# A change to a kernel

A Trainium2 kernel in raw Bass. Each change is traced through the code before it is run; then its result is given, and at the end why.

## The inputs

From the reference program:

~~~python
kernel_name = 'mk_decoder_preln_d1_seqx_r2_84d666'
~~~

The reference program's inputs, by name, type and shape:

~~~text
x: float32 [16, 100, 512]
ctx_1024: float32 [16, 722, 512]
L0_attn_WQ: float32 [512, 2048]
L0_attn_bQ: float32 [2048]
L0_attn_WK: float32 [512, 512]
L0_attn_bK: float32 [512]
L0_attn_WV: float32 [512, 2048]
L0_attn_bV: float32 [2048]
L0_attn_WO: float32 [512, 512]
L0_attn_bO: float32 [512]
L0_attn_sink_scalars: float32 [64]
L0_attn_v_nulls: float32 [64, 32]
L0_xattn_Wq: float32 [512, 512]
L0_xattn_bq: float32 [512]
L0_xattn_Wk: float32 [512, 512]
L0_xattn_bk: float32 [512]
L0_xattn_Wv: float32 [512, 512]
L0_xattn_bv: float32 [512]
L0_xattn_Wo: float32 [512, 512]
L0_xattn_bo: float32 [512]
L0_ffn_w_freq_real: float32 [512, 512]
L0_ffn_w_freq_imag: float32 [512, 512]
L0_ffn_bias: float32 [512]
~~~

## The kernel

This version passes the check below. Parts that the changes do not touch are left out, as marked.

~~~python
from contextlib import ExitStack
import numpy as np
import concourse.bass as bass
import concourse.mybir as mybir
F32 = mybir.dt.float32
F32R = mybir.dt.float32r
ALU = mybir.AluOpType
ACT = mybir.ActivationFunctionType
AX = mybir.AxisListType
B, T, D, KV = 16, 100, 512, 722
DH, NH, NBR = 32, 16, 4
CC = D // 128
BRANCHES = [(16, 0), (128, 16), (128, 0), (256, 144)]
LIVE = [br for br, (high, low) in enumerate(BRANCHES) if low < T]
NL = len(LIVE)
# ... lines 16 to 19 left out
RMS_EPS = float(np.finfo(np.float32).eps)
REMOVED = -3.0e38
class At:
    def __init__(self, const, reg=None, factor=1):
        self.const, self.reg, self.factor = const, reg, factor
    def next(self, n=1):
        return At(self.const + n, self.reg, self.factor)
    def count(self, per, k):
        n = self.const * per + k
        return n if self.reg is None else self.reg * (self.factor * per) + n
def need(eng, sem, value):
    if not isinstance(value, int) or value > 0:
        eng.wait_ge(sem, value)
# ... lines 33 to 36 left out
        self.eng, self.sem, self.n = eng, sem, 0
# ... lines 38 to 56 left out
def spectral_program(nc, A, M):
    FOLDS = ("pp", "mp", "pm", "mm")
    even, pairs, odd = slice(0, D // 2 + 1), slice(1, D // 2), slice(D // 2 + 1, D)
    with ExitStack() as ctx:
        sb = lambda n, s, d=F32: ctx.enter_context(nc.sbuf_tensor("sp_" + n, s, d))
        sem = lambda n: ctx.enter_context(nc.semaphore("sp_" + n))
        W = {n: sb("W" + n, [128, CC, D]) for n in FOLDS}
        Y = W["pp"]
        G, X = sb("G", [128, CC, D]), sb("X", [128, CC, D])
# ... lines 66 to 121 left out
def self_program(nc, A, x1_dram):
    NQ = NL * D
    NQK = NQ + D
# ... lines 125 to 129 left out
    RING = NH * NL * T // D
    SV = 2
    with ExitStack() as ctx:
        sb = lambda n, s, d=F32: ctx.enter_context(nc.sbuf_tensor("sa_" + n, s, d))
        ps = lambda n, s: ctx.enter_context(nc.psum_tensor("sa_" + n, s, F32))
        sem = lambda n: ctx.enter_context(nc.semaphore("sa_" + n))
# ... lines 136 to 139 left out
        ident = sb("ident", [128, 128])
        cos, sin = sb("cos", [T, DH // 2]), sb("sin", [T, DH // 2])
        bias_qk, bias_o = sb("bias_qk", [T, NQK]), sb("bias_o", [T, D])
        bv3, vn3, es3, k3, r3, cb = (sb(n, [128, CC]) for n in ("bv3", "vn3", "es3", "k3", "r3", "cb"))
        bvl = sb("bvl", [128, NL, CC])
        xin, xn, xres, x1 = (sb(n, [T, D]) for n in ("xin", "xn", "xres", "x1"))
        stats, mv, rstd = sb("stats", [T, 6]), sb("mv", [T, 2]), sb("rstd", [T, 1])
        xT = sb("xT", [128, CC, T])
# ... lines 148 to 157 left out
        ctxT = rb[:, 0, :].rearrange("p (c q) -> p c q", c=CC)
# ... lines 159 to 176 left out
        pick_ready, y_mm, x1_ready = sem("pick_ready"), sem("y_mm"), sem("x1_ready")
        piece = lambda n: slice(D * n, D * n + D)
# ... lines 179 to 214 left out
        def batch_of(dram, b, n):
            i = b.const + n if b.reg is None else b.reg + (b.const + n)
            return dram[bass.ds(i, 1)].rearrange("o t d -> (o t) d")
# ... lines 218 to 236 left out
        def _(pool):
# ... lines 238 to 249 left out
            def body(b, cur, prev, nxt):
# ... lines 251 to 257 left out
                for g in range(QB + 1):
                    if cur and g < NH // 4:
                        pool.wait_ge(e_ready, b.count(NH, 4 * g + 4))
                        order.mark(pool.tensor_tensor(step[:, :], minus_half[0:1, 0:1], minus_half[0:1, 0:1], ALU.mult))
                        for br in LIVE:
# ... lines 263 to 265 left out
                            for base, sign in windows:
                                order.after(order.n)
                                ins = pool.affine_select(
# ... lines 269 to 333 left out
        def _(dve):
            for u, (_, _, high, low, c, to) in enumerate(UNITS):
                dve.wait_ge(hi_made, u + 1)
                dve.tensor_tensor(low[:, c, to], stage[u % RING], high[:, c, to].bitcast(F32),
                                  ALU.subtract).then_inc(lo_made, 1)
# ... lines 339 to 341 left out
            dve.tensor_tensor(V[0:1, :, :].rearrange("p n d -> p (n d)"), rq[0:1, 0:NQ], qk[0:1, D:D + NQ],
                              ALU.subtract).then_inc(null_values, 1)
# ... lines 344 to 356 left out
            half = DH // 2
# ... lines 358 to 362 left out
            def body(b, cur, prev, nxt):
# ... lines 364 to 367 left out
                if nxt:
                    need(dve, xT_mm, b.count(1, 1))
                    dve.wait_ge(rstd_ready, bn.count(1, 1))
                    dve.tensor_scalar(xn[:, :], xin[:, :], mv[:, 0:1], rstd[:, :],
                                      ALU.subtract, ALU.mult).then_inc(xn_ready, 1)
                if cur:
                    for g in range(QC // 4):
                        dve.wait_ge(hT_hi, b.count(QC // 4, g + 1))
                        dve.tensor_tensor(qkTl[:, 4 * g:4 * g + 4, :], heads(pp[:, qk_bank(g), 0:4 * T], 4),
                                          qkTh[:, 4 * g:4 * g + 4, :].bitcast(F32), ALU.subtract).then_inc(hT_lo, 1)
                if prev:
                    need(dve, x1_out, b.count(16, -16))
                    dve.wait_ge(xres_ready, b.count(1, 0))
                    dve.wait_ge(y_mm, b.count(1, 0))
                    dve.tensor_tensor(x1[:, :], pw[0:T, :], xres[:, :], ALU.add).then_inc(x1_ready, 1)
                if nxt:
                    dve.wait_ge(xT_hi, bn.count(1, 1))
                    dve.tensor_copy(xT[:, :, :], heads(pt[:, 0:CC * T], CC)).then_inc(xT_copy, 1)
                    dve.wait_ge(xT_copy, bn.count(1, 1))
                    dve.tensor_tensor(xTl[:, :, :], xT[:, :, :], xTh[:, :, :].bitcast(F32), ALU.subtract).then_inc(xT_lo, 1)
                    for n in range(QB + 1):
                        if n < QB:
                            dve.wait_ge(qk_mm, bn.count(QB, n + 1))
                            dve.tensor_tensor(qk[:, D * n:D * n + D], pp[0:T, qk_bank(n), :],
                                              bias_qk[:, D * n:D * n + D], ALU.add).then_inc(qk_ready, 1)
                        if n:
                            part = ss[:, NH * (n - 1):NH * n]
                            dve.wait_ge(sq_ready, bn.count(QB, n))
                            ins = dve.tensor_reduce(part, rq3[:, NH * (n - 1):NH * n, :], AX.X, ALU.add)
                            if n <= NL:
                                then(ins)
                                ins = dve.tensor_scalar(part, part, 1.0 / DH, RMS_EPS, ALU.mult, ALU.add)
                            ins.then_inc(ss_ready, 1)
                    need(dve, v3_mm, b.count(1, 1))
                    dve.tensor_reduce(xsum[:, :], xT[:, :, :], AX.X, ALU.add).then_inc(sum_ready, 1)
# ... lines 403 to 405 left out
                if nxt:
# ... lines 407 to 413 left out
                    dve.tensor_tensor(second, second, t3, ALU.add).then_inc(roped, 1)
                if cur:
# ... lines 416 to 418 left out
                    dve.tensor_tensor(out3[:, :], out3[:, :], cb[:, :], ALU.add).then_inc(out3_ready, 1)
                    dve.wait_ge(num_mm, b.count(HK, HK))
                    for n in range(NL):
                        dve.wait_ge(rb_ready, b.count(NL, n + 1))
                        dve.tensor_tensor(rb[:, n, :], pq[:, n, 0:CC * T], rb[:, n, :], ALU.mult).then_inc(num_used, 1)
# ... lines 424 to 429 left out
                    dve.tensor_tensor(rb[:, 0, :], rb[:, 0, :], rb[:, 2, :], ALU.add).then_inc(ctx_ready, 1)
# ... lines 431 to 433 left out
        def _(pe):
            pe.wait_ge(lo_made, CC * QB)
            def body(b, cur, prev, nxt):
# ... lines 437 to 476 left out
                if prev:
# ... lines 478 to 481 left out
                    last.then_inc(y_mm, 1)
# ... lines 483 to 545 left out
class Tile:
    REST = 4 * T - 3 * 128
    def __init__(self, i):
        self.i = i
        self.rest = i == 12
        self.g, self.t = divmod(i, 3)
        self.rows = 4 * self.REST if self.rest else 128
# ... lines 553 to 563 left out
def cross_program(nc, A, M, x1_dram, out_dram):
    NT = 13
    STEPS = [[Tile(i) for i in range(NT)][2 * s:2 * s + 2] for s in range(7)]
    TILES = [t for s in STEPS for t in s]
    KC = 6
    HALF = 3 * 128
# ... lines 570 to 580 stand in the diff
        ps = lambda n, s: ctx.enter_context(nc.psum_tensor("ca_" + n, s, F32))
        sem = lambda n: ctx.enter_context(nc.semaphore("ca_" + n))
        chunks = lambda t, n: t.rearrange("p (c d) -> p c d", c=n)
        WkH, WkL, WvH, WvL = (sb(n, [128, CC, D], F32R) for n in ("WkH", "WkL", "WvH", "WvL"))
        WqT, WoT = sb("WqT", [128, CC, D]), sb("WoT", [128, CC, D])
        ident = sb("ident", [128, 128])
        tail_keys = sb("tail_keys", [128, 1])
        bq, bk, bv = (sb(n, [128, CC]) for n in ("bq", "bk", "bv"))
        bias_o, bias_f = sb("bias_o", [T, D]), sb("bias_f", [T, D])
        minus_half, minus_one = sb("minus_half", [T, 1]), sb("minus_one", [128, 1])
        raw = sb("raw", [128, 2, HALF])
        cH, cL = sb("cH", [128, CC, HALF], F32R), sb("cL", [128, CC, HALF], F32R)
        K32 = sb("K32", [128, HALF])
        KH = [sb(f"KH{p}", [128, CC, KV], F32R) for p in range(2)]
        KL = [sb(f"KL{p}", [128, CC, KV], F32R) for p in range(2)]
        V = [sb(f"V{p}", [128, KC, D]) for p in range(2)]
# ... lines 597 to 611 stand in the diff
        pO, pF, pX = ps("pO", [128, 512]), ps("pF", [128, 2, 512]), ps("pX", [128, 512])
        scores = pS[:, SPLIT:SPLIT + KV]
        NUM, DEN = 0, 2 * T
        GROUPS = 5
# ... lines 616 to 619 left out
        ctx_in, x_in, x2_free = sem("ctx_in"), sem("x_in"), sem("x2_free")
        ctx_hi, ctx_lo = sem("ctx_hi"), sem("ctx_lo")
        kv_mm, kv_out, k_hi, k_lo = sem("kv_mm"), sem("kv_out"), sem("k_hi"), sem("k_lo")
        var1_ready, rstd1_ready, xn1_ready, x1T_mm, x1T_ready = (
# ... lines 624 to 630 stand in the diff
        picked, f_ready, z_ready, rz_ready, p_ready = (sem(n) for n in ("picked", "f_ready", "z_ready", "rz_ready", "p_ready"))
        pt_mm, pt_ready, o_mm, o_kept, ot_ready = (
            sem(n) for n in ("pt_mm", "pt_ready", "o_mm", "o_kept", "ot_ready"))
        y_mm, x2_ready, x2f_ready, f_mm, out_ready = (sem(n) for n in ("y_mm", "x2_ready", "x2f_ready", "f_mm", "out_ready"))
        SETUP = [(WqT[:, :, :], A["WqT"].rearrange("(c p) o -> p c o", p=128)),
                 (WoT[:, :, :], A["WoT"].rearrange("(c p) o -> p c o", p=128)),
                 (ident[:, :], A["ident"]), (tail_keys[:, :], A["tail_keys"]),
                 (bq[:, :], A["xbq"]), (bk[:, :], A["xbk"]), (bv[:, :], A["xbv"]),
                 (bias_o[:, :], A["xbo"][0:1, :].broadcast_to((T, D))),
                 (bias_f[:, :], A["ffn_bias"][0:1, :].broadcast_to((T, D)))]
# ... lines 641 to 646 stand in the diff
            return b.next(-1), ({0: 10, 1: 11, 2: 12, 3: 9}[t.i] if n == 4 else NT - n + t.i)
        def each_batch(eng, body):
            body(At(-1), 1, tiles=False, prev=False, nxt=True)
            body(At(0), 0, tiles=True, prev=False, nxt=True)
            with eng.Fori(0, (B - 2) // 2) as i:
                body(At(1, i, 2), 1, tiles=True, prev=True, nxt=True)
# ... lines 653 to 655 left out
        def batch_of(dram, b, n):
            i = b.const + n if b.reg is None else b.reg * b.factor + (b.const + n)
            return dram[bass.ds(i, 1)].rearrange("o t d -> (o t) d")
        def tiles_at(s, b, par, tiles, prev, nxt):
            nb, np_ = b.next(1), 1 - par
            pb = b.next(-1)
            cur = [(b, par, t) for t in STEPS[s]] if tiles else []
            if s:
                last = [(b, par, t) for t in STEPS[s - 1]] if tiles else []
            else:
                last = [(pb, 1 - par, t) for t in STEPS[6]] if prev else []
            if s < 6:
# ... lines 668 to 674 stand in the diff
            if t.rest:
                return GROUPS - 1
            return t.g if t.t == 2 else None
        def slices(s, part, b, par, tiles, nxt):
            if s == 0:
                return [(b, par, n) for n in PLAN[s][part]] if tiles else []
            return [(b.next(), 1 - par, n) for n in PLAN[s][part]] if nxt else []
        block = ctx.enter_context(nc.Block())
        @block.sync
        def _(sp):
            for t, a in SETUP:
                sp.dma_start(t, a).then_inc(setup_in, 16)
            for u, (w, _, _, c) in enumerate(WSPLIT):
                sp.dma_start(W[u % 4][:, 0:D] if u < 4 else S[u % 4][:, 0:D], w[128 * c:128 * c + 128, :]).then_inc(w_in, 16)
            def load_context(b, half):
                k0, kn = HALVES[half]
                i = b.const + 1 if b.reg is None else b.reg * b.factor + (b.const + 1)
                for piece in range(2):
                    need(sp, ctx_hi, b.next().count(4, 2 * half + piece))
                    need(sp, ctx_lo, b.next().count(4, 2 * half + piece))
                    src = A["ctxT"][bass.ds(i, 1), 256 * piece:256 * piece + 256, k0:k0 + kn]
                    sp.dma_start(raw[:, :, 0:kn], src.rearrange("o (c p) k -> p (o c) k", p=128)).then_inc(ctx_in, 16)
            def body(b, par, tiles, prev, nxt):
                if nxt:
# ... lines 699 to 712 stand in the diff
        @block.gpsimd
        def _(pool):
            for t in (QH[:, :, :], QL[:, :, :], RH[:, :], RL[:, :]):
                pool.memset(t.bitcast(F32), 0.0).then_inc(zeroed, 1)
# ... lines 717 to 720 left out
            def key_low(bn, pn, n):
                half, _, g = SLICES[n]
# ... lines 723 to 725 left out
                pool.tensor_tensor(KL[pn][:, g, k0:k0 + kn], K32[:, 0:kn],
                                   KH[pn][:, g, k0:k0 + kn].bitcast(F32), ALU.subtract).then_inc(k_lo, 1)
            def context_low(bn, piece):
# ... lines 729 to 731 left out
                pool.wait_ge(ctx_hi, bn.count(4, piece + 1))
                pool.tensor_tensor(cL[:, cs, 0:kn], raw[:, :, 0:kn], cH[:, cs, 0:kn].bitcast(F32),
                                   ALU.subtract).then_inc(ctx_lo, 1)
            def shifts(tb, tp, t):
                r, rows = ring(t, tp), slice(0, t.rows)
                pool.wait_ge(peaked, tb.count(NT, t.i + 1))
                settle(pool)
                pool.tensor_scalar(shift[rows, r:r + 1], top[r][rows, 0:1], -SCALE, None,
                                   ALU.mult).then_inc(shift_ready, 1)
            def weights(tb, tp, t):
# ... lines 742 to 754 stand in the diff
                    return
                if n == 0:
                    need(pool, y_mm, tb.count(1, 0))
                pool.wait_ge(o_kept, tb.count(GROUPS, n + 1))
                pool.tensor_tensor(ctxT[:, n, :], NR[:, 0, :], NR[:, 1, :], ALU.mult).then_inc(ot_ready, 1)
            def query_low(bn):
                pool.drain()
                for h in range(4):
# ... lines 763 to 765 left out
                    pool.tensor_tensor(QL[rows, :, cols], qT[rows, :, :], QH[rows, :, cols].bitcast(F32),
                                       ALU.subtract).then_inc(q_lo, 1)
                pool.wait_ge(q_hi, bn.count(5, 5))
                pool.wait_ge(q_lo, bn.count(5, 4))
                pool.tensor_tensor(chunks(RL[3 * DH:128, :], 4)[:, :, 0:REST], qT[3 * DH:128, :, T - REST:T],
                                   chunks(RH[3 * DH:128, :], 4)[:, :, 0:REST].bitcast(F32),
                                   ALU.subtract).then_inc(q_lo, 1)
                pool.wait_ge(q_lo, bn.count(5, 5))
# ... lines 774 to 780 stand in the diff
                    for x in last:
# ... lines 782 to 788 stand in the diff
                        pool.wait_ge(var2_ready, b.count(1, 0))
                        pool.tensor_tensor(rstd[:, :], mv[:, 1:2], minus_half[:, :], ALU.pow).then_inc(rstd2_ready, 1)
                    if s in (1, 4) and nxt:
                        context_low(bn, 2 * (s // 3) + 1)
                    if s == 5 and nxt:
                        query_low(bn)
# ... lines 795 to 808 stand in the diff
                order.finish()
            each_batch(pool, body)
        @block.tensor
        def _(pe):
# ... lines 813 to 819 left out
            def project(bn, pn, n):
                half, kind, k = SLICES[n]
                k0, kn = HALVES[half]
                if n % 7 == 0:
                    pe.wait_ge(ctx_lo, bn.count(4, 2 * half + 2))
                need(pe, kv_out, bn.count(NSL, n - 1))
                for c in range(CC):
                    if kind == "K":
                        cols = slice(128 * k, 128 * k + 128)
                        last = split3(pe, pF[:, n % 2, 0:kn], WkH[:, c, cols], WkL[:, c, cols],
                                      cH[:, c, 0:kn], cL[:, c, 0:kn], c == 0, c == CC - 1)
                    else:
                        keys = slice(KEY0[k] - k0, KEY0[k] - k0 + 128)
                        last = split3(pe, pF[:, n % 2, :], cH[:, c, keys], cL[:, c, keys],
                                      WvH[:, c, :], WvL[:, c, :], c == 0, c == CC - 1)
                last.then_inc(kv_mm, 1)
            def transposed(x, done):
                for c in range(CC):
                    last = pe.transpose(pX[:, T * c:T * c + T], x[:, 128 * c:128 * c + 128], ident[0:T, 0:T])
                last.then_inc(done, 1)
            def score(tb, tp, t):
                if t.i == 0 or t.rest:
                    pe.wait_ge(q_lo, tb.count(5, 5 if t.rest else 4))
                if t.t == 0 or t.rest:
                    pe.wait_ge(k_lo, tb.count(8, 5 + min(t.g, 3)))
                need(pe, s_ready, tb.count(NT, t.i))
                parts = [(slice(0, 512 - SPLIT), slice(SPLIT, 512)), (slice(512 - SPLIT, KV), slice(512, KV + SPLIT))]
                for keys, cols in parts:
                    out = pS[0:t.rows, cols]
                    if t.rest:
                        for g in range(4):
                            rows = slice(t.rows * g, t.rows * g + t.rows)
                            last = split3(pe, out, RH[:, rows], RL[:, rows], KH[tp][:, g, keys], KL[tp][:, g, keys],
                                          g == 0, g == 3)
                    else:
                        rows = slice(128 * t.t, 128 * t.t + 128)
                        last = split3(pe, out, QH[:, t.g, rows], QL[:, t.g, rows],
                                      KH[tp][:, t.g, keys], KL[tp][:, t.g, keys], True, True)
                last.then_inc(s_mm, 1)
            def weights_T(tb, tp, t):
                pe.wait_ge(p_ready, tb.count(NT, t.i + 1))
                need(pe, pt_ready, tb.count(NT, t.i))
# ... lines 862 to 871 stand in the diff
                    pe.wait_ge(kv_out, tb.count(NSL, NSL))
                if t.rest:
                    pe.wait_ge(o_kept, tb.count(GROUPS, 3))
                elif t.t == 0:
                    need(pe, o_kept, tb.count(GROUPS, max(t.g - 1, 0)))
                settle(pe)
                if t.rest:
                    n = t.rows
                    pe.matmul(pO[3 * DH:128, DEN:DEN + n], rZ[0:n, r:r + 1].broadcast_to((n, DH)), ident[0:n, 0:n],
                              start=True, stop=True)
                    for g in range(4):
                        at = NUM + REST * g
                        for k in range(KC):
                            last = pe.matmul(pO[3 * DH:128, at:at + REST], V[tp][:, k, 128 * g + 3 * DH:128 * g + 128],
                                             PT[:, k, REST * g:REST * g + REST], start=k == 0, stop=k == KC - 1)
                    last.then_inc(o_mm, 1)
                    return
                at = T * (t.g % 2)
                for _, cols, to, g, q in t.blocks():
                    pe.matmul(pO[to:to + DH, DEN + at + q.start:DEN + at + q.stop],
                              rZ[:, r:r + 1].broadcast_to((128, DH)), ident[:, cols], start=True, stop=True)
                for k in range(KC):
                    for _, cols, to, g, q in t.blocks():
                        last = pe.matmul(pO[to:to + DH, NUM + at + q.start:NUM + at + q.stop],
                                         V[tp][:, k, 128 * g + to:128 * g + to + DH], PT[:, k, cols],
                                         start=k == 0, stop=k == KC - 1)
                        if k == KC - 1:
                            last.then_inc(o_mm, 1)
# ... lines 900 to 949 stand in the diff
            for u, (_, wh, _, c) in enumerate(WSPLIT):
                src = W[u % 4] if u < 4 else S[u % 4]
                act.wait_ge(w_in, 16 * len(WSPLIT))
                act.activation(wh[:, c, :], src[:, 0:D], ACT.Copy).then_inc(w_hi, 1)
# ... lines 954 to 956 left out
            def context_high(bn, piece):
# ... lines 958 to 960 left out
                act.wait_ge(ctx_in, bn.count(64, 16 * (piece + 1)))
                act.activation(cH[:, cs, 0:kn], raw[:, :, 0:kn], ACT.Copy).then_inc(ctx_hi, 1)
            def keep(bn, pn, n):
                half, kind, k = SLICES[n]
                act.wait_ge(kv_mm, bn.count(NSL, n + 1))
                if kind == "V":
                    scale = tail_keys[:, 0:1] if k == KC - 1 else 1.0
                    act.activation(V[pn][:, k, :], pF[:, n % 2, :], ACT.Copy, scale=scale).then_inc(kv_out, 1)
                    return
                k0, kn = HALVES[half]
                i = 4 * half + k
                need(act, k_lo, bn.count(8, i))
                act.activation(K32[:, 0:kn], pF[:, n % 2, 0:kn], ACT.Identity,
                               bias=bk[:, k:k + 1]).then_inc(kv_out, 1)
                act.wait_ge(kv_out, bn.count(NSL, n + 1))
                act.activation(KH[pn][:, k, k0:k0 + kn], K32[:, 0:kn], ACT.Copy).then_inc(k_hi, 1)
            def exps_left(tb, tp, t):
                r, rows = ring(t, tp), slice(0, t.rows)
                ob, oi = before(tb, t, RING)
# ... lines 980 to 983 left out
                need(act, rz_ready, ob.count(NT, oi + 1))
                act.activation(top[r][rows, :], top[r][rows, :], ACT.Exp, bias=shift[rows, r:r + 1],
                               scale=SCALE, accum_out=Z[rows, r:r + 1]).then_inc(z_ready, 1)
            def exps(tb, tp, t):
# ... lines 988 to 1000 stand in the diff
                act.activation(PT[:, :, 0:t.rows], chunks(pT[:, 0:KC * 128], KC)[:, :, 0:t.rows],
                               ACT.Copy).then_inc(pt_ready, 1)
            def keep_output(tb, tp, t):
                n = group_of(t)
                if n is None:
                    return
                need(act, ot_ready, tb.count(GROUPS, n))
                act.wait_ge(o_mm, parts_done(tb, t))
                src = pO[:, 0:4 * T].rearrange("p (a g q) -> p a g q", a=2, g=2)[:, :, n % 2, :]
                out = NR[:, :, :]
                if t.rest:
                    src, out = (x[3 * DH:128, :, 0:4 * REST] for x in (src, out))
                act.activation(out, src, ACT.Copy).then_inc(o_kept, 1)
# ... lines 1014 to 1020 stand in the diff
                        context_high(bn, 2 * (s // 3) + 1)
                    if s == 5 and nxt:
                        need(act, s_mm, b.count(NT, NT - 1 if tiles else 0))
                        act.wait_ge(q_ready, bn.count(CC, CC))
# ... lines 1025 to 1064 stand in the diff
            order = Order(dve, dve_order)
            dve.memset(pO[:, :], 0.0).then_inc(zeroed, 1)
            dve.wait_ge(setup_in, 16 * len(SETUP))
            dve.tensor_copy(xT[:, :, :], bv[:, :].unsqueeze(2).broadcast_to((128, CC, T))).then_inc(zeroed, 1)
            for u, (_, wh, wl, c) in enumerate(WSPLIT):
                src = W[u % 4] if u < 4 else S[u % 4]
                dve.wait_ge(w_hi, u + 1)
                dve.tensor_tensor(wl[:, c, :], src[:, 0:D], wh[:, c, :].bitcast(F32), ALU.subtract).then_inc(w_lo, 1)
            dve.wait_ge(bias_mm, 1)
            dve.tensor_tensor(bias_o[:, :], pX[0:T, :], bias_o[:, :], ALU.add).then_inc(bias_ready, 1)
# ... lines 1075 to 1081 stand in the diff
                        ob, oi = before(tb, t, RING)
# ... lines 1083 to 1089 stand in the diff
                            if k:
                                if k == 1:
                                    dve.wait_ge(removed, tb.count(NT, t.i + 1))
                                    settle(dve)
# ... lines 1094 to 1096 left out
                        for tb, tp, t in cur:
                            r, rows = ring(t, tp), slice(0, t.rows)
                            eight = top[r][rows, 8 * k:8 * k + 8]
                            if k == 0:
                                ob, oi = before(tb, t, RING)
# ... lines 1102 to 1108 stand in the diff
                            if k == TOPK // 8 - 1:
# ... lines 1110 to 1128 stand in the diff
                        if k == 0 and s == 4 and prev:
                            dve.wait_ge(x1T_mm, bn.count(1, 1) if nxt else b.count(1, 1) if tiles else b.count(1, 0))
# ... lines 1131 to 1146 stand in the diff
    x1_dram = nc.dram_tensor("x1_scratch", (B, T, D), F32, kind="Internal").ap()
    self_program(nc, A, x1_dram)
    with nc.sbuf_tensor("spectral_M", [128, CC, D], F32) as M:
        spectral_program(nc, A, M)
        cross_program(nc, A, M, x1_dram, out)
# ... lines 1152 to 1198 left out
~~~

## The check

Each version is built for the chip and then run in the instruction-level simulator with its race detector on. The run must end, and the outputs must be finite and agree with the reference within bounds. A version can fail by a data race, a semaphore race, a deadlock, NaN or inf, wrong values, a read of memory that it has not written, or a refusal by the build. The simulator fills memory that was never written with NaN and refuses most reads of bytes that still belong to an earlier tile. The race detector takes semaphore waits and drains, with what follows from them, as order. Queue order serves between TensorE's matmuls and transposes, except in the row-tile case below; on another engine it does not order a compute instruction's write after an earlier compute instruction's read, whatever the distance. It also counts as data races, when nothing orders them, two engines on one PSUM bank and 32-partition quadrant, reads included; two matmuls from different row tiles of one tiling mode into one bank and quadrant; and two Pool instructions in which different Q7 cores both read or both write the same 16 partitions, the cores being counted from each operand's start partition. A wait on an engine's compute instruction covers its earlier compute instructions. Most reads of SBUF or PSUM bytes last written under another tensor's name are refused, padding included.

## Change 1, to the kernel above

~~~diff
--- before.py
+++ after.py
@@ -570,11 +570,11 @@
     HALVES = [(0, HALF), (HALF, KV - HALF)]
     KEY0 = [128 * k for k in range(KC - 1)] + [KV - 128]
     SPLIT = 150
-    RING = 4
+    RING, SLOTS = 4, 7
     SLICES = [(half, kind, n) for half in range(2) for kind, n in
               [("K", g) for g in range(4)] + [("V", 3 * half + k) for k in range(3)]]
     NSL = len(SLICES)
-    PLAN = [([12], [13]), ([], [0, 1]), ([2], [3, 4]), ([5], [6]), ([], [7, 8]), ([9], [10]), ([], [11])]
+    PLAN = [([12], [13]), ([], [0, 1]), ([2], [3]), ([4, 5], [6]), ([], [7, 8, 9]), ([10], []), ([], [11])]
     assert [n for a, b in PLAN[1:] + PLAN[:1] for n in a + b] == list(range(NSL))
     with ExitStack() as ctx:
         sb = lambda n, s, d=F32: ctx.enter_context(nc.sbuf_tensor("ca_" + n, s, d))
@@ -597,15 +597,14 @@
         QH, QL = sb("QH", [128, CC, 4 * T], F32R), sb("QL", [128, CC, 4 * T], F32R)
         REST = Tile.REST
         RH, RL = (sb(n, [128, 5 * 4 * REST], F32R) for n in ("RH", "RL"))
-        S = [sb(f"S{r}", [128, KV]) for r in range(RING)]
+        S = [sb(f"S{r}", [128, KV]) for r in range(SLOTS)]
         W = [sb(f"W{r}", [128, KV]) for r in range(RING)]
         top = [sb(f"top{r}", [128, TOPK]) for r in range(RING)]
-        shift, Z, rZ = (sb(n, [128, RING]) for n in ("shift", "Z", "rZ"))
+        shift, Z, rZ = (sb(n, [128, r]) for n, r in (("shift", RING), ("Z", RING), ("rZ", SLOTS)))
         PT = sb("PT", [128, KC, 128])
         NR = sb("NR", [128, 2, T])
         ctxT = sb("ctxT", [128, CC, T])
         xin, xn, x2 = (sb(n, [T, D]) for n in ("xin", "xn", "x2"))
-        xb = [sb(f"xb{p}", [T, D]) for p in range(2)]
         stats, mv, rstd = sb("stats", [T, 6]), sb("mv", [T, 2]), sb("rstd", [T, 1])
         xT, qT = sb("xT", [128, CC, T]), sb("qT", [128, CC, T])
         pS, pT = ps("pS", [128, 1024]), ps("pT", [128, 1024])
@@ -624,7 +623,7 @@
             sem(n) for n in ("var1_ready", "rstd1_ready", "xn1_ready", "x1T_mm", "x1T_ready"))
         var2_ready, rstd2_ready, xn2_ready, x2T_mm, x2T_ready = (
             sem(n) for n in ("var2_ready", "rstd2_ready", "xn2_ready", "x2T_mm", "x2T_ready"))
-        xb_ready = sem("xb_ready")
+        xb_in, xb_ready = sem("xb_in"), sem("xb_ready")
         q_mm, q_ready, q_hi, q_lo = sem("q_mm"), sem("q_ready"), sem("q_hi"), sem("q_lo")
         s_mm, s_ready, shift_ready, e_ready = sem("s_mm"), sem("s_ready"), sem("shift_ready"), sem("e_ready")
         peaked, removed = sem("peaked"), sem("removed")
@@ -641,6 +640,12 @@
         WSPLIT = [(A["WkT"], WkH, WkL, c) for c in range(CC)] + [(A["WvT"], WvH, WvL, c) for c in range(CC)]
         def ring(t, b_par):
             return (t.i + 2 * b_par) % RING
+        def slot(t):
+            return SLOTS - 1 if t.rest else 2 * (t.i // 2 % 3) + t.i % 2
+        def slot_before(b, t):
+            if t.rest:
+                return b.next(-1), t.i
+            return (b, t.i - 6) if t.i >= 6 else (b.next(-1), t.i + 6)
         def before(b, t, n):
             if t.i >= n:
                 return b, t.i - n
@@ -668,7 +673,11 @@
                 coming = [(b, par, t) for t in STEPS[s + 1]] if tiles else []
             else:
                 coming = [(nb, np_, t) for t in STEPS[0]] if nxt else []
-            return cur, last, coming
+            if s > 1:
+                old = [(b, par, t) for t in STEPS[s - 2]] if tiles else []
+            else:
+                old = [(pb, 1 - par, t) for t in STEPS[5 + s]] if prev else []
+            return cur, last, old, coming
         def parts_done(b, t, before=False):
             return b.count(PARTS, 2 * t.i if before else min(2 * t.i + 2, PARTS))
         def group_of(t):
@@ -699,14 +708,14 @@
                     if not tiles:
                         load_context(b, 0)
                     need(sp, xn1_ready, b.count(1, 1))
-                    need(sp, xb_ready, b.count(1, 1))
                     sp.dma_start(xin[:, :], batch_of(x1_dram, b, 1)).then_inc(x_in, 16)
                     if tiles:
                         load_context(b, 0)
+                if prev:
+                    sp.wait_ge(x2_free, b.count(16, 0))
+                    sp.dma_start(x2[:, :], batch_of(x1_dram, b, -1)).then_inc(xb_in, 16)
+                if nxt:
                     load_context(b, 1)
-                if prev:
-                    sp.wait_ge(out_ready, b.count(1, 0))
-                    sp.dma_start(batch_of(out_dram, b, -1), x2[:, :]).then_inc(x2_free, 16)
             sp.sem_inc(x2_free, 16)
             each_batch(sp, body)
             sp.wait_ge(x2_free, 16 * B + 16)
@@ -742,13 +751,14 @@
                 r, rows = ring(t, tp), slice(0, t.rows)
                 pool.wait_ge(e_ready, tb.count(NT, t.i + 1))
                 pool.wait_ge(f_ready, tb.count(NT, t.i + 1))
-                pool.tensor_tensor(S[r][rows, :], S[r][rows, :], W[r][rows, :], ALU.subtract).then_inc(p_ready, 1)
+                k = slot(t)
+                pool.tensor_tensor(S[k][rows, :], S[k][rows, :], W[r][rows, :], ALU.subtract).then_inc(p_ready, 1)
             def inverse(tb, tp, t):
-                r, rows = ring(t, tp), slice(0, t.rows)
-                ob, oi = before(tb, t, RING)
+                r, k, rows = ring(t, tp), slot(t), slice(0, t.rows)
+                ob, oi = slot_before(tb, t)
                 need(pool, o_mm, parts_done(ob, Tile(oi)))
                 pool.wait_ge(z_ready, tb.count(NT, t.i + 1))
-                pool.tensor_tensor(rZ[rows, r:r + 1], Z[rows, r:r + 1], minus_one[rows, :], ALU.pow).then_inc(rz_ready, 1)
+                pool.tensor_tensor(rZ[rows, k:k + 1], Z[rows, r:r + 1], minus_one[rows, :], ALU.pow).then_inc(rz_ready, 1)
             def place_output(tb, tp, t):
                 n = group_of(t)
                 if n is None or t.rest:
@@ -774,7 +784,7 @@
             def body(b, par, tiles, prev, nxt):
                 bn, pn = b.next(), 1 - par
                 for s in range(7):
-                    cur, last, coming = tiles_at(s, b, par, tiles, prev, nxt)
+                    cur, last, old, coming = tiles_at(s, b, par, tiles, prev, nxt)
                     first, second = (slices(s, part, b, par, tiles, nxt) for part in range(2))
                     for x in last:
                         weights(*x)
@@ -782,7 +792,7 @@
                         inverse(*x)
                     for x in cur:
                         shifts(*x)
-                    if s == 1 and nxt:
+                    if s == 0 and nxt:
                         pool.wait_ge(var1_ready, bn.count(1, 1))
                         pool.tensor_tensor(rstd[:, :], mv[:, 1:2], minus_half[:, :], ALU.pow).then_inc(rstd1_ready, 1)
                     if s == 3 and prev:
@@ -795,14 +805,14 @@
                     for x in first + second:
                         if SLICES[x[2]][1] == "K":
                             key_low(*x)
-                    for x in last:
+                    for x in old:
                         place_output(*x)
                     if s in (0, 3) and nxt:
                         context_low(bn, 2 * (s // 3))
-                    if s == 2 and nxt:
+                    if s == 1 and prev:
                         pool.wait_ge(bias_ready, 1)
-                        pool.wait_ge(xn1_ready, bn.count(1, 1))
-                        pool.tensor_tensor(xb[pn][:, :], xin[:, :], bias_o[:, :], ALU.add).then_inc(xb_ready, 1)
+                        pool.wait_ge(xb_in, b.count(16, 0))
+                        pool.tensor_tensor(x2[:, :], x2[:, :], bias_o[:, :], ALU.add).then_inc(xb_ready, 1)
                     if s == 5 and prev:
                         pool.wait_ge(xn2_ready, b.count(1, 0))
                         pool.tensor_tensor(x2[:, :], x2[:, :], bias_f[:, :], ALU.add).then_inc(x2f_ready, 1)
@@ -862,10 +872,10 @@
                 settle(pe)
                 for k in range(KC):
                     last = pe.transpose(pT[:, 128 * k:128 * k + t.rows],
-                                        S[ring(t, tp)][0:t.rows, KEY0[k]:KEY0[k] + 128], ident[0:t.rows, 0:t.rows])
+                                        S[slot(t)][0:t.rows, KEY0[k]:KEY0[k] + 128], ident[0:t.rows, 0:t.rows])
                 last.then_inc(pt_mm, 1)
             def values(tb, tp, t):
-                r = ring(t, tp)
+                r = slot(t)
                 pe.wait_ge(pt_ready, tb.count(NT, t.i + 1))
                 pe.wait_ge(rz_ready, tb.count(NT, t.i + 1))
                 if t.i == 0:
@@ -900,50 +910,48 @@
             def body(b, par, tiles, prev, nxt):
                 bn = b.next()
                 for s in range(7):
-                    cur, last, coming = tiles_at(s, b, par, tiles, prev, nxt)
+                    cur, last, old, coming = tiles_at(s, b, par, tiles, prev, nxt)
+                    if old:
+                        weights_T(*old[0])
                     if coming:
                         score(*coming[0])
                     for x in slices(s, 0, b, par, tiles, nxt):
                         project(*x)
-                    if last:
-                        weights_T(*last[0])
-                    if s == 1 and prev:
+                    if old:
+                        values(*old[0])
+                    if s == 5 and prev:
+                        pe.wait_ge(x2T_ready, b.count(1, 0))
+                        for c in range(CC):
+                            ins = pe.matmul(pX[0:T, :], xT[:, c, :], M[:, c, :], start=c == 0, stop=c == CC - 1)
+                        ins.then_inc(f_mm, 1)
+                    if s == 1 and nxt:
+                        pe.wait_ge(xn1_ready, bn.count(1, 1))
+                        transposed(xn, x1T_mm)
+                    if len(old) > 1:
+                        weights_T(*old[1])
+                    if len(coming) > 1:
+                        score(*coming[1])
+                    if s == 2 and prev:
+                        if nxt:
+                            pe.wait_ge(q_ready, bn.count(CC, CC))
                         pe.wait_ge(ot_ready, b.count(GROUPS, 0))
                         for c in range(CC):
                             ins = pe.matmul(pX[0:T, :], ctxT[:, c, :], WoT[:, c, :], start=c == 0, stop=c == CC - 1)
                         ins.then_inc(y_mm, 1)
-                    if s == 3 and nxt:
+                    for x in slices(s, 1, b, par, tiles, nxt):
+                        project(*x)
+                    if s == 1 and nxt:
                         pe.wait_ge(x1T_ready, bn.count(1, 1))
                         for o in range(CC):
                             for c in range(CC):
                                 ins = pe.matmul(pX[:, T * o:T * o + T], WqT[:, c, 128 * o:128 * o + 128], xT[:, c, :],
                                                 start=c == 0, stop=c == CC - 1)
                         ins.then_inc(q_mm, 1)
-                    if s == 5 and prev:
-                        pe.wait_ge(x2T_ready, b.count(1, 0))
-                        for c in range(CC):
-                            ins = pe.matmul(pX[0:T, :], xT[:, c, :], M[:, c, :], start=c == 0, stop=c == CC - 1)
-                        ins.then_inc(f_mm, 1)
-                    if last:
-                        values(*last[0])
-                    if len(coming) > 1:
-                        score(*coming[1])
-                    if len(last) > 1:
-                        weights_T(*last[1])
-                    for x in slices(s, 1, b, par, tiles, nxt):
-                        project(*x)
-                    if s == 2 and nxt:
-                        if prev:
-                            pe.wait_ge(x2_ready, b.count(1, 0))
-                        pe.wait_ge(xn1_ready, bn.count(1, 1))
-                        transposed(xn, x1T_mm)
                     if s == 4 and prev:
-                        if nxt:
-                            pe.wait_ge(q_ready, bn.count(CC, CC))
                         pe.wait_ge(xn2_ready, b.count(1, 0))
                         transposed(xn, x2T_mm)
-                    if len(last) > 1:
-                        values(*last[1])
+                    if len(old) > 1:
+                        values(*old[1])
             each_batch(pe, body)
         @block.scalar
         def _(act):
@@ -988,13 +996,13 @@
                 r, rows = ring(t, tp), slice(0, t.rows)
                 act.wait_ge(removed, tb.count(NT, t.i + 1))
                 act.wait_ge(shift_ready, tb.count(NT, t.i + 1))
-                act.activation(S[r][rows, :], S[r][rows, :], ACT.Exp, bias=shift[rows, r:r + 1],
+                act.activation(S[slot(t)][rows, :], S[slot(t)][rows, :], ACT.Exp, bias=shift[rows, r:r + 1],
                                scale=SCALE).then_inc(e_ready, 1)
             def keep_scores(tb, tp, t):
-                ob, oi = before(tb, t, RING)
+                ob, oi = slot_before(tb, t)
                 need(act, pt_mm, ob.count(NT, oi + 1))
                 act.wait_ge(s_mm, tb.count(NT, t.i + 1))
-                act.activation(S[ring(t, tp)][0:t.rows, :], scores[0:t.rows, :], ACT.Copy).then_inc(s_ready, 1)
+                act.activation(S[slot(t)][0:t.rows, :], scores[0:t.rows, :], ACT.Copy).then_inc(s_ready, 1)
             def keep_weights_T(tb, tp, t):
                 need(act, o_mm, parts_done(tb, t, before=True))
                 act.wait_ge(pt_mm, tb.count(NT, t.i + 1))
@@ -1014,7 +1022,9 @@
             def body(b, par, tiles, prev, nxt):
                 bn, pn = b.next(), 1 - par
                 for s in range(7):
-                    cur, last, coming = tiles_at(s, b, par, tiles, prev, nxt)
+                    cur, last, old, coming = tiles_at(s, b, par, tiles, prev, nxt)
+                    if old:
+                        keep_weights_T(*old[0])
                     for x in last:
                         exps_left(*x)
                     if s in (1, 4) and nxt:
@@ -1025,40 +1035,42 @@
                         for h in range(4):
                             rows = slice(DH * h, DH * h + DH)
                             act.activation(QH[rows, :, T * h:T * h + T], qT[rows, :, :], ACT.Copy).then_inc(q_hi, 1)
+                    if coming:
+                        keep_scores(*coming[0])
+                    if s == 5 and nxt:
                         need(act, s_mm, b.count(NT, NT if tiles else 0))
                         act.activation(chunks(RH[3 * DH:128, :], 4)[:, :, 0:REST], qT[3 * DH:128, :, T - REST:T],
                                        ACT.Copy).then_inc(q_hi, 1)
                     for x in slices(s, 0, b, par, tiles, nxt):
                         keep(*x)
-                    if last:
-                        keep_weights_T(*last[0])
-                    if coming:
-                        keep_scores(*coming[0])
-                    if last:
-                        keep_output(*last[0])
-                    if len(last) > 1:
-                        keep_weights_T(*last[1])
+                    if old:
+                        keep_output(*old[0])
+                    if s == 1 and nxt:
+                        act.wait_ge(x1T_mm, bn.count(1, 1))
+                        act.activation(xT[:, :, :], chunks(pX[:, 0:CC * T], CC), ACT.Copy).then_inc(x1T_ready, 1)
+                    if len(old) > 1:
+                        keep_weights_T(*old[1])
                     if len(coming) > 1:
                         keep_scores(*coming[1])
-                    if s == 3 and nxt:
+                    for x in cur:
+                        exps(*x)
+                    for x in slices(s, 1, b, par, tiles, nxt):
+                        keep(*x)
+                    if s == 1 and nxt:
                         act.wait_ge(q_mm, bn.count(1, 1))
                         for c in range(CC):
                             act.activation(qT[:, c, :], pX[:, T * c:T * c + T], ACT.Identity,
                                            bias=bq[:, c:c + 1]).then_inc(q_ready, 1)
-                    for x in slices(s, 1, b, par, tiles, nxt):
-                        keep(*x)
-                    if s == 2 and nxt:
-                        act.wait_ge(x1T_mm, bn.count(1, 1))
-                        act.activation(xT[:, :, :], chunks(pX[:, 0:CC * T], CC), ACT.Copy).then_inc(x1T_ready, 1)
                     if s == 4 and prev:
                         act.wait_ge(x2T_mm, b.count(1, 0))
                         act.activation(xT[:, :, :], chunks(pX[:, 0:CC * T], CC), ACT.Copy).then_inc(x2T_ready, 1)
                     if s in (0, 3) and nxt:
                         context_high(bn, 2 * (s // 3))
-                    for x in cur:
-                        exps(*x)
-                    if len(last) > 1:
-                        keep_output(*last[1])
+                    if len(old) > 1:
+                        keep_output(*old[1])
+                    if s == 6 and prev:
+                        act.wait_ge(out_ready, b.count(1, 0))
+                        act.dma_start(batch_of(out_dram, b, -1), x2[:, :]).then_inc(x2_free, 16)
             each_batch(act, body)
         @block.vector
         def _(dve):
@@ -1075,7 +1087,7 @@
             def body(b, par, tiles, prev, nxt):
                 bn, pb = b.next(), b.next(-1)
                 for s in range(7):
-                    cur, last, coming = tiles_at(s, b, par, tiles, prev, nxt)
+                    cur, last, old, coming = tiles_at(s, b, par, tiles, prev, nxt)
                     n_of = {}
                     for tb, tp, t in cur:
                         r, rows = ring(t, tp), slice(0, t.rows)
@@ -1083,7 +1095,7 @@
                         need(dve, z_ready, ob.count(NT, oi + 1))
                         dve.wait_ge(s_ready, tb.count(NT, t.i + 1))
                         settle(dve)
-                        dve.max(top[r][rows, 0:8], S[r][rows, :]).then_inc(peaked, 1)
+                        dve.max(top[r][rows, 0:8], S[slot(t)][rows, :]).then_inc(peaked, 1)
                     for k in range(TOPK // 8):
                         for tb, tp, t in cur:
                             r, rows = ring(t, tp), slice(0, t.rows)
@@ -1102,7 +1114,7 @@
                                 need(dve, p_ready, ob.count(NT, oi + 1))
                                 dve.wait_ge(peaked, tb.count(NT, t.i + 1))
                                 settle(dve)
-                                dve.match_replace(W[r][rows, :], eight, S[r][rows, :], REMOVED).then_inc(removed, 1)
+                                dve.match_replace(W[r][rows, :], eight, S[slot(t)][rows, :], REMOVED).then_inc(removed, 1)
                                 continue
                             order.after(n_of[t.i])
                             ins = dve.match_replace(W[r][rows, :], eight, W[r][rows, :], REMOVED)
@@ -1110,19 +1122,23 @@
                                 ins.then_inc(picked, 1)
                             else:
                                 n_of[t.i] = order.mark(ins)
-                        if k == 0 and s == 1 and nxt:
+                        if k == 0 and s == 0 and nxt:
                             dve.wait_ge(x_in, bn.count(16, 16))
                             row_stats(dve, order, xin[:, :], stats[:, :], mv[:, :], var1_ready)
-                        if k == 0 and s == 2 and prev:
-                            dve.wait_ge(y_mm, b.count(1, 0))
-                            dve.wait_ge(xb_ready, b.count(1, 0))
-                            dve.wait_ge(x2_free, b.count(16, 0))
-                            dve.tensor_tensor(x2[:, :], pX[0:T, :], xb[1 - par][:, :], ALU.add).then_inc(x2_ready, 1)
-                        if k == 0 and s == 2 and nxt:
+                        if k == 2 and s == 0 and nxt:
                             dve.wait_ge(rstd1_ready, bn.count(1, 1))
                             dve.tensor_scalar(xn[:, :], xin[:, :], mv[:, 0:1], rstd[:, :],
                                               ALU.subtract, ALU.mult).then_inc(xn1_ready, 1)
+                        if k == 3 and s == 1 and prev:
+                            dve.wait_ge(ot_ready, b.count(GROUPS, -1))
+                            dve.wait_ge(o_kept, b.count(GROUPS, 0))
+                            rest = [chunks(NR[3 * DH:128, i, 0:4 * REST], 4) for i in range(2)]
+                            dve.tensor_tensor(ctxT[3 * DH:128, :, T - REST:T], rest[0], rest[1],
+                                              ALU.mult).then_inc(ot_ready, 1)
                         if k == 0 and s == 3 and prev:
+                            dve.wait_ge(y_mm, b.count(1, 0))
+                            dve.wait_ge(xb_ready, b.count(1, 0))
+                            dve.tensor_tensor(x2[:, :], pX[0:T, :], x2[:, :], ALU.add).then_inc(x2_ready, 1)
                             dve.wait_ge(x2_ready, b.count(1, 0))
                             settle(dve)
                             row_stats(dve, order, x2[:, :], stats[:, :], mv[:, :], var2_ready)
@@ -1131,16 +1147,10 @@
                             dve.wait_ge(rstd2_ready, b.count(1, 0))
                             dve.tensor_scalar(xn[:, :], x2[:, :], mv[:, 0:1], rstd[:, :],
                                               ALU.subtract, ALU.mult).then_inc(xn2_ready, 1)
-                        if k == 1 and s == 6 and prev:
+                        if k == 0 and s == 6 and prev:
                             dve.wait_ge(f_mm, b.count(1, 0))
                             dve.wait_ge(x2f_ready, b.count(1, 0))
                             dve.tensor_tensor(x2[:, :], pX[0:T, :], x2[:, :], ALU.add).then_inc(out_ready, 1)
-                        if k == 3 and s == 0 and prev:
-                            dve.wait_ge(ot_ready, b.count(GROUPS, -1))
-                            dve.wait_ge(o_kept, b.count(GROUPS, 0))
-                            rest = [chunks(NR[3 * DH:128, i, 0:4 * REST], 4) for i in range(2)]
-                            dve.tensor_tensor(ctxT[3 * DH:128, :, T - REST:T], rest[0], rest[1],
-                                              ALU.mult).then_inc(ot_ready, 1)
                 order.finish()
             each_batch(dve, body)
 def program(nc, A, out):
~~~

### Trace

1. The hunks in order:
- 570: SLOTS = 7, and PLAN is changed.
- 597: S gets seven buffers, rZ seven columns, and xb is removed.
- 624: semaphore xb_in is added.
- 641: slot and slot_before are added.
- 668: tiles_at also returns `old`, two steps back.
- 699 (sync): the xb_ready wait goes; x2 is now loaded from x1_dram after x2_free, ahead of load_context(b, 1); the store leaves this queue.
- 742 (Pool): weights and inverse use slots.
- 774 to 808 (Pool): rstd1 moves from s == 1 to s == 0, place_output takes `old`, and the bias is added into x2 at s == 1.
- 862 to 949 (PE): the transposes and values are for `old`; y, x1T, q and f are reordered.
- 988 to 1064 (ACT): S slots, keep_weights_T and keep_output on `old`, x1T/q copies moved to s == 1, output store at s == 6.
- 1075 to 1146 (DVE): row_stats for xin moves to s == 0, xn to k == 2 of s == 0, the rest product to s == 1, and the y add to s == 3.

2. PLAN. Reading PLAN[1:] and then PLAN[0] gives 0,1 | 2,3 | 4,5,6 | 7,8,9 | 10 | 11 | 12,13. That is 0 to 13, so the assert holds.

3. Slots. slot(i) = 2*(i//2 % 3) + i%2 gives 0,1,2,3,4,5,0,1,2,3,4,5 for tiles 0 to 11, and 6 for tile 12. slot_before gives i-6 from tile 6 on, otherwise i+6 of the previous batch, which is the same slot. The rest tile takes its own predecessor. keep_scores waits on pt_mm of that predecessor, and inverse on its o_mm parts. For tile 6, scored in s = 2, the predecessor is tile 0. It is in `old` at s = 2, and PE runs weights_T(old[0]) before score(coming[0]), so no cycle shows there.

4. Space. Growth is 3*2888 + 12 - 2*2048 = 4580 bytes per partition. The sum of printed large tensors:
- Weights 49152, M 8192, ident 512, biases 4096, raw 3072, cH/cL 12288, K32 1536, KH/KL 46208, V 24576.
- QH/QL 12800, RH/RL 2560, S 20216, W 11552, PT 3072, NR 800, ctxT 1600, xin/xn/x2 6144, xT/qT 3200.
- Total 211576.

`top` adds 16*TOPK, and the small tensors add about 156. With TOPK = 32 that is 212244, against about 208 KiB usable, by the SBUF page of the Trainium skill. It fits by about 600 bytes before padding. TOPK and any padding are not in the printed lines, so this stays a slight risk of refusal.

5. The x2 chain. Sync waits `x2_free, b.count(16, 0)`. At b = 1 that is 16, from `sp.sem_inc(x2_free, 16)`. The load raises xb_in to 16; Pool at s == 1 waits xb_in 16*b = 16 and adds bias_o. DVE at s == 3 waits xb_ready 1 and y_mm 1. The store at s == 6 waits out_ready 1 and raises x2_free to 32, which the b = 2 load awaits. Only one transfer on each of these semaphores is in flight at a time, so the full count means that the data landed. The final 16*B + 16 agrees with B stores plus the first increment.

6. Is xin still protected now that the xb_ready wait is gone? Pool no longer reads xin. DVE's row_stats and xn precede xn1_ready, and sync waits for it before reloading. The reload is ordered.

7. The move of the first normalisation to s == 0 needs the first trip run by hand, since sync issues several waits before it loads xin. The first call is body(At(-1), 1, tiles=False, prev=False, nxt=True), so b = -1 and bn = 0.

8. Sync in that body, in queue order. `if not tiles: load_context(b, 0)` comes first. For piece 0, `need(sp, ctx_hi, b.next().count(4, 0))` is 0, so there is no wait, and the DMA raises ctx_in to 16. For piece 1, the waits are ctx_hi >= 1 and ctx_lo >= 1, from count(4, 1) at const 0. Only afterwards come `need(sp, xn1_ready, 0)`, which is skipped, and the xin DMA that raises x_in to 16. So x_in depends on ctx_lo reaching 1.

9. ACT in s = 0 has no last, old, cur or coming: s < 6 gives `coming` only if tiles. It reaches context_high(bn, 0), waits ctx_in 16, and raises ctx_hi to 1. That half of the sync wait is met.

10. DVE in s = 0: cur is empty, and at k == 0 it executes `dve.wait_ge(x_in, bn.count(16, 16))`, which is 16. row_stats, which raises var1_ready, lies behind it. DVE stands until the xin load lands.

11. Pool in s = 0: weights, inverse and shifts have nothing to do. Next is `if s == 0 and nxt: pool.wait_ge(var1_ready, bn.count(1, 1))`, which asks for 1. Only further down the same body stands `if s in (0, 3) and nxt: context_low(bn, 2 * (s // 3))`, whose subtract carries `.then_inc(ctx_lo, 1)`. A wait in the Pool stream holds everything behind it.

12. The ring is closed. Pool waits for var1_ready from DVE; DVE waits for x_in from sync; sync waits for ctx_lo >= 1; and ctx_lo comes from Pool behind its own wait. Does another increment of ctx_lo exist? The printed lines have just the one in context_low, called from the s in (0, 3) and s in (1, 4) places, both after the wait. The left-out Pool setup lines precede the body and cannot be read, but a context subtraction there would break the bn.count(4, ...) numbering. Before the change the var1_ready wait stood at s == 1, after context_low(bn, 0) of s == 0, so sync could get past piece 1.

13. Would later bodies matter? With tiles true, xin is loaded before load_context(b, 0), so the ring exists only in the first body. That body always runs and no timing avoids it.

14. Remaining places, briefly. PE's y at s == 2 waits ot_ready b.count(GROUPS, 0); the rest product feeding it is now at s == 1, k == 3 on DVE and depends on keep_output(old[0]) of s == 1, which precedes it. The ACT and PE order for x1T and q in s == 1 agrees. The pX users follow one another through waits such as those on y_mm, q_ready and xn2_ready. None of these is reached.

15. Weighing. The circular wait in the first body is certain on every schedule and comes before any tile is processed. A refusal for space is the only thing that could precede it, and the sum fits as far as it can be formed. The forecast is a hang: Pool, DVE and sync waiting on each other at b = -1, s = 0.

Verdict before the run: it deadlocks (chance of passing: 3 in 100).

### Result

The version deadlocked.

~~~text
DeadlockException: Deadlock detected!
simulate(): machine quiescent with 55 timeline(s) still parked — deadlock:
  core 0 I-2930: parked on SemWait { wait: SyncWait { sync_type: semaphore, id: 181, ant_name: Some("ca_ctx_lo"), wait_mode: sem_ge_imm, wait_value: Some(1), wait_reg: None }, receive_overhead_ns: 0 }
  core 0 I-3087: parked on SemWait { wait: SyncWait { sync_type: semaphore, id: 186, ant_name: Some("ca_var1_ready"), wait_mode: sem_ge_imm, wait_value: Some(1), wait_reg: None }, receive_overhead_ns: 35 }
  core 0 I-4027: parked on SemWait { wait: SyncWait { sync_type: semaphore, id: 188, ant_name: Some("ca_xn1_ready"), wait_mode: sem_ge_imm, wait_value: Some(1), wait_reg: None }, receive_overhead_ns: 29 }
[cut]
~~~

## Trying a fix

Steps 8 to 12 found this ring. I-2930 is the ca_ctx_lo >= 1 wait of step 8, and I-3087 the ca_var1_ready >= 1 wait of step 11. I-4027, parked on ca_xn1_ready >= 1, is a follower. Loading xin ahead of both context pieces breaks the ring.

~~~diff
--- before.py
+++ after.py
@@ -706,10 +706,7 @@
             def body(b, par, tiles, prev, nxt):
                 if nxt:
-                    if not tiles:
-                        load_context(b, 0)
                     need(sp, xn1_ready, b.count(1, 1))
                     sp.dma_start(xin[:, :], batch_of(x1_dram, b, 1)).then_inc(x_in, 16)
-                    if tiles:
-                        load_context(b, 0)
+                    load_context(b, 0)
                 if prev:
                     sp.wait_ge(x2_free, b.count(16, 0))
~~~

At b = -1 the xn1_ready count is 0, so xin loads without a wait. DVE then raises var1_ready, and Pool passes to context_low, which frees piece 1. Later bodies keep their order, and no count or space changes. The remaining risk is a second fault in the later steps, such as a race on qT, xT or pX, or an error in the slots that the deadlock hid. The printed orders appear to hold. Chance of passing: 80 in 100.

The patched version passed the check.

The run confirms that loading `xin` first breaks the ring, and that the later bodies end without a race or wrong values in the simulator; the patched version was not run on a chip. The patch cures the fault and adds no wait. It gives up the first body's early context load: both pieces of half 0 are now issued behind the `xin` load. Later bodies keep their order.

## Why change 1 failed

The rule that decides comes from the code: each queue stops at its own wait, so an increment behind a wait cannot serve that wait. Before the change Pool's `var1_ready` wait stood at `s == 1`, behind `context_low(bn, 0)` of s = 0, and this protected sync's context-first order. The Trainium skill's page on debugging hangs lists unsatisfiable semaphore waits as a cause of hangs, so a chip would be expected to hang too (not run).

The trace in hindsight. The forecast was right, and steps 7 to 12 decided it by running the b = -1 body queue by queue. The sum of large tensors in step 4 recounts to 211576. The roughly 600 bytes are what is left once `top` and the small tensors are added, and "With TOPK = 32" is a guess at an unprinted value. That the program built and ran settles the doubt about space. Step 12 also leaned on unread Pool setup lines for further ctx_lo increments; the deadlock shows that none brought the count to 1. Step 14's "None of these is reached" goes too far: in the body of b = -1 the PE queue has nothing to do before `pe.wait_ge(xn1_ready, bn.count(1, 1))` at `s == 1`, and parks there. By the printed lines that is I-4027. The orders behind that wait and in later bodies were not exercised by the failing run, but the patched version keeps those lines and passed.

To carry over. When a wait is moved earlier in one engine's stream, list the increments that now stand behind it and follow them through the other queues in every form of the body. The prologue needs its own pass, since a branch such as `if not tiles` may issue the loads there in a different order.
